# PSUM bank placement of the attention projection, the semaphore waits around it, and the tensor engine's entry into the first query front

A Trainium2 kernel in raw Bass, reviewed for correctness before it was run.

## The reference

~~~python
import numpy as np
import jax
import jax.numpy as jnp
def _softmax(x, axis=-1):
    return jax.nn.softmax(x, axis=axis)
def _gelu(x):
    return jax.nn.gelu(x, approximate=True)
def _silu(x):
    return jax.nn.silu(x)
def _sigmoid(x):
    return jax.nn.sigmoid(x)
def _layernorm(x, axis=-1, eps=1e-05):
    m = jnp.mean(x, axis=axis, keepdims=True)
    v = jnp.var(x, axis=axis, keepdims=True)
    return (x - m) / jnp.sqrt(v + eps)
def _scatter_add(tgt, idx, src, axis=0):
    return tgt.at[idx].add(src)
def _segment_sum(src, seg, n):
    return jax.ops.segment_sum(src, seg, n)
kernel_name = 'mk_adj_ffn_d1_adj_r2_e08331'
def setup_inputs(seed: int=0):
    np.random.seed(seed)
    _w = jnp.asarray
    def _rec_inputs():
        import jax
        import jax.numpy as jnp
        _gk = jax.random.key(seed)
        x = -0.0002928 + 1 * jax.random.normal(jax.random.fold_in(_gk, 1), (16, 512, 128), jnp.float32)
        _a = jax.random.bernoulli(jax.random.fold_in(_gk, 2), 0.0078125, (16, 512, 512))
        _a = jnp.logical_or(_a, jnp.swapaxes(_a, -1, -2))
        _a = jnp.logical_or(_a, jnp.eye(512, dtype=bool))
        adj = _a.astype(jnp.int32)
        return (x, adj)
    x, adj = _rec_inputs()
    def _L0_gnn_setup():
        import jax, jax.numpy as jnp
        import numpy as np
        key = jax.random.key(seed)
        k1, k2, k3, k4 = jax.random.split(key, 4)
        B, N, F, U = (8, 1024, 128, 128)
        x = jax.random.normal(k1, (B, N, F), dtype=jnp.float32)
        adj = jax.random.randint(k2, (B, N, N), 0, 2, dtype=jnp.int32)
        W_msg = jax.random.normal(k3, (F, U), dtype=jnp.float32) / np.sqrt(F)
        W_upd = jax.random.normal(k4, (F, U), dtype=jnp.float32) / np.sqrt(F)
        bias = jnp.zeros((U,), dtype=jnp.float32)
        return {'x': x, 'adj': adj, 'W_msg': W_msg, 'W_upd': W_upd, 'bias': bias}
    _L0_gnn_all = _L0_gnn_setup()
    _L0_gnn_in = {k: v for k, v in _L0_gnn_all.items() if k in ('W_msg', 'W_upd', 'bias')}
    del _L0_gnn_all
    def _L0_ffn_setup():
        import jax, jax.numpy as jnp
        import numpy as np
        DIM = 128
        HEADS = 8
        NUM_KEYS = 128
        NUM_KV = NUM_KEYS ** 2
        PK_TOPK = 16
        FINAL_TOPK = 16
        DIM_KEY = DIM // 2
        P = 2
        def _pk(x, Wq_pk, pk_keys):
            b, n, _ = x.shape
            q = (x @ Wq_pk).reshape(b, n, P, HEADS, DIM_KEY).transpose(2, 0, 1, 3, 4)
            sim = jnp.einsum('pbnhd,pkhd->pbnhk', q, pk_keys)
            scores, idx = jax.lax.top_k(sim, PK_TOPK)
            idx0 = idx[0]
            idx1 = idx[1] * NUM_KEYS
            index = (idx0[..., :, None] + idx1[..., None, :]).reshape(b, n, HEADS, PK_TOPK * PK_TOPK)
            score = (scores[0][..., :, None] + scores[1][..., None, :]).reshape(b, n, HEADS, PK_TOPK * PK_TOPK)
            final_scores, pk_idx = jax.lax.top_k(score, FINAL_TOPK)
            final_indices = jnp.take_along_axis(index, pk_idx, axis=-1)
            final_scores = jax.nn.softmax(final_scores, axis=-1)
            return (final_scores, final_indices)
        key = jax.random.key(seed)
        ks = jax.random.split(key, 7)
        b, n = (2, 512)
        std = 0.02
        x = jax.random.normal(ks[0], (b, n, DIM), dtype=jnp.float32)
        Wq_pk = jax.random.normal(ks[1], (DIM, P * HEADS * DIM_KEY), dtype=jnp.float32) * std
        pk_keys = jax.random.normal(ks[2], (P, NUM_KEYS, HEADS, DIM_KEY), dtype=jnp.float32) * std
        Wq = jax.random.normal(ks[3], (DIM, HEADS * DIM), dtype=jnp.float32) * std
        keys_table = jax.random.normal(ks[4], (NUM_KV * HEADS, DIM), dtype=jnp.float32) * std
        values_table = jax.random.normal(ks[5], (NUM_KV * HEADS, DIM), dtype=jnp.float32) * std
        Wo = jax.random.normal(ks[6], (DIM * HEADS, DIM), dtype=jnp.float32) * std
        return {'x': x, 'Wq_pk': Wq_pk, 'pk_keys': pk_keys, 'Wq': Wq, 'keys_table': keys_table, 'values_table': values_table, 'Wo': Wo}
    _L0_ffn_all = _L0_ffn_setup()
    _L0_ffn_in = {k: v for k, v in _L0_ffn_all.items() if k in ('Wq_pk', 'pk_keys', 'Wq', 'keys_table', 'values_table', 'Wo')}
    del _L0_ffn_all
    return {'x': x, 'adj': adj, 'L0_gnn_W_msg': _L0_gnn_in['W_msg'], 'L0_gnn_W_upd': _L0_gnn_in['W_upd'], 'L0_gnn_bias': _L0_gnn_in['bias'], 'L0_ffn_Wq_pk': _L0_ffn_in['Wq_pk'], 'L0_ffn_pk_keys': _L0_ffn_in['pk_keys'], 'L0_ffn_Wq': _L0_ffn_in['Wq'], 'L0_ffn_keys_table': _L0_ffn_in['keys_table'], 'L0_ffn_values_table': _L0_ffn_in['values_table'], 'L0_ffn_Wo': _L0_ffn_in['Wo']}
def reference(x, adj, L0_gnn_W_msg, L0_gnn_W_upd, L0_gnn_bias, L0_ffn_Wq_pk, L0_ffn_pk_keys, L0_ffn_Wq, L0_ffn_keys_table, L0_ffn_values_table, L0_ffn_Wo):
    import jax
    import jax.numpy as jnp
    def _L0_gnn_ref(x, adj, W_msg, W_upd, bias):
        import jax, jax.numpy as jnp
        import numpy as np
        a = adj.astype(x.dtype)
        h = jnp.einsum('bnf,fu->bnu', x, W_msg)
        msg_sum = jnp.einsum('bij,biu->bju', a, h)
        deg = jnp.sum(a, axis=1)
        messages = jnp.where(deg[..., None] > 0, msg_sum / jnp.maximum(deg, 1.0)[..., None], 0.0)
        out = jnp.einsum('bnf,fu->bnu', x, W_upd) + messages + bias
        return jax.nn.relu(out)
    def _L0_ffn_ref(x, Wq_pk, pk_keys, Wq, keys_table, values_table, Wo):
        import jax, jax.numpy as jnp
        import numpy as np
        DIM = 128
        HEADS = 8
        NUM_KEYS = 128
        NUM_KV = NUM_KEYS ** 2
        PK_TOPK = 16
        FINAL_TOPK = 16
        DIM_KEY = DIM // 2
        P = 2
        def _pk(x, Wq_pk, pk_keys):
            b, n, _ = x.shape
            q = (x @ Wq_pk).reshape(b, n, P, HEADS, DIM_KEY).transpose(2, 0, 1, 3, 4)
            sim = jnp.einsum('pbnhd,pkhd->pbnhk', q, pk_keys)
            scores, idx = jax.lax.top_k(sim, PK_TOPK)
            idx0 = idx[0]
            idx1 = idx[1] * NUM_KEYS
            index = (idx0[..., :, None] + idx1[..., None, :]).reshape(b, n, HEADS, PK_TOPK * PK_TOPK)
            score = (scores[0][..., :, None] + scores[1][..., None, :]).reshape(b, n, HEADS, PK_TOPK * PK_TOPK)
            final_scores, pk_idx = jax.lax.top_k(score, FINAL_TOPK)
            final_indices = jnp.take_along_axis(index, pk_idx, axis=-1)
            final_scores = jax.nn.softmax(final_scores, axis=-1)
            return (final_scores, final_indices)
        b, n, d = x.shape
        q = (x @ Wq).reshape(b, n, HEADS, DIM) * DIM ** (-0.5)
        kv_scores, indices = _pk(x, Wq_pk, pk_keys)
        offsets = jnp.arange(HEADS, dtype=indices.dtype) * NUM_KV
        ind = indices + offsets[None, None, :, None]
        k = jnp.einsum('bnhk,bnhkd->bnhd', kv_scores, keys_table[ind])
        v = jnp.einsum('bnhk,bnhkd->bnhd', kv_scores, values_table[ind])
        sim = jnp.einsum('bihd,bjhd->bhij', q, k)
        neg = -jnp.finfo(sim.dtype).max
        causal = jnp.tril(jnp.ones((n, n), dtype=bool))
        sim = jnp.where(causal, sim, neg)
        attn = jax.nn.softmax(sim, axis=-1)
        out = jnp.einsum('bhij,bjhd->bhid', attn, v)
        out = out.transpose(0, 2, 1, 3).reshape(b, n, HEADS * DIM)
        return out @ Wo
    x = x + _L0_gnn_ref(_layernorm(x, axis=-1), adj, L0_gnn_W_msg, L0_gnn_W_upd, L0_gnn_bias)
    x = x + _L0_ffn_ref(_layernorm(x, axis=-1), L0_ffn_Wq_pk, L0_ffn_pk_keys, L0_ffn_Wq, L0_ffn_keys_table, L0_ffn_values_table, L0_ffn_Wo)
    return x
_drawn_inputs = setup_inputs
def setup_inputs(seed=0):
    import zlib
    import numpy as np
    out = dict(_drawn_inputs(seed))
    spreads = {'L0_gnn_bias': (0.0, 0.1)}
    factors = {'L0_ffn_Wq_pk': 8.0,
     'L0_ffn_pk_keys': 8.0,
     'L0_ffn_Wq': 64.0,
     'L0_ffn_keys_table': 64.0,
     'L0_ffn_values_table': 8.0,
     'L0_ffn_Wo': 8.0}
    for name, (base, spread) in spreads.items():
        noise = np.random.default_rng([zlib.crc32(name.encode()), seed]).standard_normal(out[name].shape)
        drawn = base * np.exp(spread * noise) if base else spread * noise
        out[name] = jnp.asarray(drawn.astype(out[name].dtype))
    for name, factor in factors.items():
        out[name] = (out[name] * factor).astype(out[name].dtype)
    return out
~~~

## The kernel before

This version failed with a data race:

~~~text
PsumBankConflict: PSUM bank conflict (core 0): Activation READ(front_ps0) and the earlier PE WRITE(front_ps0) both use PSUM bank 0, partitions 0-31, and nothing orders them: the earlier instruction is PE instruction #46 and engine Activation is only synchronized with PE instructions through #44. Two engines may not access one 2048-byte PSUM bank within the same 32-partition quadrant at the same time, reads included and whether or not their bytes overlap (here partitions 0-127 on PE and 0-127 on Activation): the bank is one single-ported RAM per partition and the hardware does not arbitrate. On trn2 the NEFF runs to completion and NRT reports TRAINIUM_NC_ERROR_TYPE_PSUM_COLLISION (NRT_EXEC_COMPLETED_WITH_ERR, code 1004), a colliding read can return corrupted data and a colliding Activation or DVE write is mostly dropped; measured for every pairing of a PE write, an Activation read or write and a DVE read or write in one block, clean across quadrants and across banks. Order the two with a semaphore wait, or put them on different banks. (neuron-cc's scheduler fences such pairs, in a pass concourse does not run; Tile serializes the accesses to each PSUM bank.)
Prior Instruction I-996 :  PE Matmult out=[dt.float32@front_ps0_set+256:[[512, 128], [1, 256]]] in=[dt.float32@w_sim_set:[[2048, 128], [1, 256]], dt.float32@x2nT_set+128:[[512, 128], [1, 128]]] start_tensor_calc=True stop_tensor_calc=True tile_size=(128, 128) tile_position=(0, 0)  update:S[sim_ready]++1
[cut]
~~~

~~~python
from concourse import bass, mybir
from concourse.alu_op_type import AluOpType as ALU
F32 = mybir.dt.float32
U32 = mybir.dt.uint32
I32 = mybir.dt.int32
ACT = mybir.ActivationFunctionType
AX = mybir.AxisListType
P = 128
B, N, D = 16, 512, 128
T = N // P
H = 8
SIDES, NKEYS, DKEY = 2, 128, 64
TOPK = 16
ROWS = NKEYS * NKEYS
STEPS = B * H
RUN = [TOPK // (i + 1) for i in range(TOPK)]
START = [sum(RUN[:i]) for i in range(TOPK)]
NCAND = sum(RUN)
GROUPS = []
for _i in range(TOPK):
    if GROUPS and RUN[GROUPS[-1][0]] == RUN[_i]:
        GROUPS[-1][1] += 1
    else:
        GROUPS.append([_i, 1])
LOWEST = -3.4e38
EPS = 1e-5
SCALE = float(D) ** -0.5
def program(nc, x, adj, w_msg, w_upd, bias, wqpk_t, keys_t, wq, table, wo, out):
    def sb(name, shape, dt=F32):
        return nc.alloc_sbuf_tensor(name, shape, dt)
    def pb(name):
        return nc.alloc_psum_tensor(name, [P, 512], F32)
    sem = nc.alloc_semaphore
    w_hu = sb("w_hu", [P, 2 * D])
    bias_all = sb("bias_all", [P, D])
    wqpk_sb = sb("wqpk_sb", [DKEY, SIDES * H * D])
    keys_sb = sb("keys_sb", [DKEY, SIDES * H * NKEYS])
    w_sim = sb("w_sim", [P, H * SIDES * NKEYS])
    wq_sb = sb("wq_sb", [P, H * D])
    wq_head = sb("wq_head", [P, D])
    wo_sb = sb("wo_sb", [P, H, D])
    ident = sb("ident", [P, P])
    mask = sb("mask", [P, N])
    iota_i = sb("iota_i", [P, NCAND], I32)
    iota_f = sb("iota_f", [P, NCAND])
    head_row = sb("head_row", [P, H])
    x_in = sb("x_in", [P, T, D])
    adj_i = sb("adj_i", [P, T, N], I32)
    adj_f = sb("adj_f", [P, T, N])
    stats = sb("stats", [P, T, 6])
    meanvar = sb("meanvar", [P, T, 2])
    var = sb("var", [P, T])
    sd = sb("sd", [P, T])
    rstd = sb("rstd", [P, T])
    rstd2 = sb("rstd2", [P, T])
    xn = sb("xn", [P, T, D])
    xnT = sb("xnT", [P, N])
    hu = sb("hu", [P, T, 2 * D + 1])
    deg = sb("deg", [P, T])
    degpos = sb("degpos", [P, T])
    upd = sb("upd", [P, T, D])
    x2 = sb("x2", [P, T, D])
    x2nT = sb("x2nT", [P, N])
    sim = sb("sim", [P, T, SIDES * NKEYS])
    sim_rest = sb("sim_rest", [P, 2 * SIDES, NKEYS])
    top_v = sb("top_v", [P, T, SIDES, TOPK])
    top_i = sb("top_i", [P, T, SIDES, TOPK], U32)
    top_f = sb("top_f", [P, T, SIDES, TOPK])
    cand = sb("cand", [P, T, NCAND])
    cand_rest = sb("cand_rest", [P, T, NCAND])
    cand_row = sb("cand_row", [P, T, NCAND])
    best = sb("best", [P, T, TOPK])
    place = sb("place", [P, T, TOPK], U32)
    onehot = sb("onehot", [P, T, TOPK, NCAND])
    gap = sb("gap", [P, T, TOPK])
    wexp = sb("wexp", [P, T, TOPK])
    wsum = sb("wsum", [P, T])
    rows = [sb(f"rows{i}", [P, T * TOPK], U32) for i in range(2)]
    wts = [sb(f"wts{i}", [P, T, TOPK]) for i in range(2)]
    qT = [sb(f"qT{i}", [P, N]) for i in range(2)]
    got = [sb(f"got{t}", [P, TOPK, 2 * D]) for t in range(T)]
    diag = [sb(f"diag{i}", [P, TOPK, P]) for i in range(2)]
    kv = sb("kv", [P, T, 2 * D])
    keyT = sb("keyT", [P, N])
    neg = sb("neg", [P, N])
    neg_max = sb("neg_max", [P, 1])
    prob = sb("prob", [P, N])
    prob_sum = sb("prob_sum", [P, 1])
    prob_inv = sb("prob_inv", [P, 1])
    probT = sb("probT", [P, N])
    headT = sb("headT", [P, P])
    acc = sb("acc", [P, T, D])
    fin = sb("fin", [P, T, D])
    front_ps = [pb("front_ps0"), pb("front_ps1")]
    comb_ps = [pb("comb_ps0"), pb("comb_ps1")]
    score_ps = pb("score_ps")
    probT_ps = pb("probT_ps")
    small_ps = pb("small_ps")
    const_ps = pb("const_ps")
    keyT_ps, headT_ps, proj_ps = (small_ps[:, i * P:(i + 1) * P] for i in range(3))
    ident_ps = const_ps[:, 0:P]
    wts_loaded = sem("wts_loaded")
    x_loaded, adj_loaded, out_stored = sem("x_loaded"), sem("adj_loaded"), sem("out_stored")
    zeroed, consts = sem("zeroed"), sem("consts")
    setup_ps, setup_sb, setup_v = sem("setup_ps"), sem("setup_sb"), sem("setup_v")
    x_used, adj_cast = sem("x_used"), sem("adj_cast")
    var_ready, sd_ready = sem("var_ready"), sem("sd_ready")
    xn_ready, xnT_ready, xnT_copied = sem("xn_ready"), sem("xnT_ready"), sem("xnT_copied")
    hu_ready, hu_copied, msg_ready = sem("hu_ready"), sem("hu_copied"), sem("msg_ready")
    wq_ready, q_ready, q_copied = sem("wq_ready"), sem("q_ready"), sem("q_copied")
    sim_ready, sim_copied, sim_used = sem("sim_ready"), sem("sim_copied"), sem("sim_used")
    gap_ready, wexp_ready, rows_ready = sem("gap_ready"), sem("wexp_ready"), sem("rows_ready")
    gathered = [sem(f"gathered{t}") for t in range(T)]
    diag_ready, combined, kv_copied = sem("diag_ready"), sem("combined"), sem("kv_copied")
    keyT_ready, keyT_copied = sem("keyT_ready"), sem("keyT_copied")
    scored, neg_ready, prob_ready = sem("scored"), sem("neg_ready"), sem("prob_ready")
    probT_ready, probT_copied = sem("probT_ready"), sem("probT_copied")
    headT_ready, headT_copied = sem("headT_ready"), sem("headT_copied")
    projected, added, fin_ready = sem("projected"), sem("added"), sem("fin_ready")
    chain = sem("chain")
    held = sem("held")
    def schedule(eng, setup, gnn, front, step):
        setup()
        gnn(0)
        front(0, 0, 0)
        with eng.Fori(0, B - 1) as b:
            with eng.Fori(0, H // 2 - 1) as i:
                step(b, i * 2, 0)
                step(b, i * 2 + 1, 1)
            step(b, H - 2, 0, gnn_too=True)
            step(b, H - 1, 1, last_head=True)
        with eng.Fori(0, H // 2 - 1) as i:
            step(B - 1, i * 2, 0)
            step(B - 1, i * 2 + 1, 1)
        step(B - 1, H - 2, 0)
        step(B - 1, H - 1, 1, last_head=True, last=True)
    block_ctx = nc.Block()
    block = block_ctx.__enter__()
    @block.sync
    def _(sp):
        def load_x(b):
            sp.dma_start(x_in[:, :, :], x[b].rearrange("(t p) d -> p t d", p=P)).then_inc(x_loaded, 16)
        def load_adj(b):
            sp.dma_start(adj_i[:, :, :], adj[b].rearrange("(t p) j -> p t j", p=P)).then_inc(adj_loaded, 16)
        def store(b):
            sp.dma_start(out[b].rearrange("(t p) d -> p t d", p=P), fin[:, :, :]).then_inc(out_stored, 16)
        load_x(0)
        load_adj(0)
        sp.dma_start(w_hu[:, 0:D], w_msg).then_inc(wts_loaded, 16)
        sp.dma_start(w_hu[:, D:2 * D], w_upd).then_inc(wts_loaded, 16)
        sp.dma_start(bias_all[:, :], bias.partition_broadcast(P)).then_inc(wts_loaded, 16)
        sp.dma_start(wqpk_sb[:, :], wqpk_t).then_inc(wts_loaded, 16)
        sp.dma_start(keys_sb[:, :], keys_t).then_inc(wts_loaded, 16)
        sp.dma_start(wq_sb[:, :], wq).then_inc(wts_loaded, 16)
        sp.dma_start(wo_sb[:, :, :], wo.rearrange("(h d) n -> d h n", d=D)).then_inc(wts_loaded, 16)
        with sp.Fori(0, B - 1) as b:
            sp.wait_ge(x_used, b + 1)
            load_x(b + 1)
            sp.wait_ge(adj_cast, b + 1)
            load_adj(b + 1)
            sp.wait_ge(fin_ready, (b + 1) * T)
            store(b)
        sp.wait_ge(fin_ready, B * T)
        store(B - 1)
        sp.wait_ge(out_stored, B * 16)
    @block.gpsimd
    def _(pool):
        pool.memset(ident[:, :], 0.0).then_inc(zeroed, 1)
        pool.memset(mask[:, :], 0.0).then_inc(zeroed, 1)
        pool.iota(iota_i[:, :], pattern=[[1, NCAND]], base=0, channel_multiplier=0).then_inc(consts, 1)
        pool.wait_ge(zeroed, 2)
        pool.affine_select(out=ident[:, :], in_=ident[:, :], compare_op=ALU.not_equal, fill=1.0, base=0,
                           pattern=[[-1, P]], channel_multiplier=1).then_inc(consts, 1)
        pool.affine_select(out=mask[:, :], in_=mask[:, :], compare_op=ALU.is_ge, fill=LOWEST, base=N - P,
                           pattern=[[-1, N]], channel_multiplier=1).then_inc(consts, 1)
        def step(s, par, first=False):
            pool.wait_ge(rows_ready, s + 1)
            pool.sem_inc(held, 1)
            for t in range(T):
                if not first:
                    pool.wait_ge(combined, s * T + (t + 1 - T))
                    pool.sem_inc(held, 1)
                for k in range(TOPK):
                    pool.indirect_dma_start(
                        out=got[t][:, k, :], out_offset=None, in_=table,
                        in_offset=bass.IndirectOffsetOnAxis(ap=rows[par][:, t * TOPK + k:t * TOPK + k + 1], axis=0),
                    ).then_inc(gathered[t], 16)
        step(0, 0, first=True)
        with pool.Fori(0, (STEPS - 2) // 2) as i:
            step(i * 2 + 1, 1)
            step(i * 2 + 2, 0)
        step(STEPS - 1, 1)
    @block.tensor
    def _(pe):
        def setup():
            pe.wait_ge(wts_loaded, 7 * 16)
            pe.wait_ge(consts, 3)
            for g in range(SIDES * H // 4):
                if g >= 2:
                    pe.wait_ge(setup_sb, g - 1)
                for j in range(4):
                    c = (g * 4 + j) * P
                    last = pe.matmul(front_ps[g % 2][:, j * P:(j + 1) * P], wqpk_sb[:, c:c + P],
                                     keys_sb[:, c:c + P], start=True, stop=True)
                last.then_inc(setup_ps, 1)
            pe.wait_ge(setup_sb, SIDES * H // 4)
            pe.wait_ge(setup_v, 1)
        def transpose_xn(n):
            pe.wait_ge(xn_ready, n + 1)
            for t in range(T):
                last = pe.transpose(front_ps[0][:, t * P:(t + 1) * P], xn[:, t, :], ident[:, :])
            last.then_inc(xnT_ready, 1)
        def gnn(b):
            if not isinstance(b, int):
                pe.wait_ge(q_copied, b * H)
                pe.wait_ge(sim_copied, b * H * 2)
            transpose_xn(b * 2)
            for i in range(2):
                if i == 0:
                    pe.wait_ge(xnT_copied, b * 2 + 1)
                for t in (2 * i, 2 * i + 1):
                    last = pe.matmul(front_ps[1 - i][:, (t % 2) * 2 * D:(t % 2 + 1) * 2 * D],
                                     xnT[:, t * P:(t + 1) * P], w_hu[:, :], start=True, stop=True)
                last.then_inc(hu_ready, 1)
            pe.wait_ge(adj_cast, b + 1)
            for i in range(2):
                pe.wait_ge(hu_copied, b * 2 + 2)
                for t in (2 * i, 2 * i + 1):
                    for j in range(T):
                        last = pe.matmul(front_ps[1 - i][:, (t % 2) * 2 * D:(t % 2) * 2 * D + D + 1],
                                         adj_f[:, j, t * P:(t + 1) * P], hu[:, j, 0:D + 1],
                                         start=(j == 0), stop=(j == T - 1))
                last.then_inc(msg_ready, 1)
            transpose_xn(b * 2 + 1)
        def front(b, h, par, first_head=False):
            f = b * H + h
            if first_head:
                pe.wait_ge(xnT_copied, b * 2 + 2)
            for i in range(2):
                if i == 0:
                    pe.wait_ge(q_copied, f)
                else:
                    pe.wait_ge(sim_copied, f * 2)
                for t in (2 * i, 2 * i + 1):
                    last = pe.matmul(front_ps[i][:, (t % 2) * 256:(t % 2 + 1) * 256], x2nT[:, t * P:(t + 1) * P],
                                     w_sim[:, bass.ds(h * 256, 256)], start=True, stop=True)
                last.then_inc(sim_ready, 1)
            pe.wait_ge(wq_ready, f + 1)
            pe.wait_ge(sim_copied, f * 2 + 1)
            pe.matmul(front_ps[0][:, :], wq_head[:, :], x2nT[:, :], start=True, stop=True).then_inc(q_ready, 1)
        def step(b, h, par, gnn_too=False, last_head=False, last=False):
            s = b * H + h
            if last_head and not last:
                front(b + 1, 0, 1 - par, first_head=True)
            elif not last:
                front(b, h + 1, 1 - par)
            def combine(t, k0, k1):
                if k0 == 0:
                    pe.wait_ge(gathered[t], s * (TOPK * 16) + TOPK * 16)
                    pe.wait_ge(diag_ready, s * T + t + 1)
                for k in range(k0, k1):
                    last = pe.matmul(comb_ps[t % 2][:, 0:2 * D], diag[t % 2][:, k, :], got[t][:, k, :],
                                     start=(k == 0), stop=(k == TOPK - 1))
                if k1 == TOPK:
                    last.then_inc(combined, 1)
            def key_transpose(t):
                pe.wait_ge(kv_copied, s * T + t + 1)
                pe.transpose(keyT_ps, kv[:, t, 0:D], ident[:, :]).then_inc(keyT_ready, 1)
            def scores(t):
                if t == 0:
                    pe.wait_ge(q_copied, s + 1)
                pe.wait_ge(keyT_copied, s * T + t + 1)
                pe.matmul(score_ps[:, 0:(t + 1) * P], qT[par][:, t * P:(t + 1) * P], keyT[:, 0:(t + 1) * P],
                          start=True, stop=True).then_inc(scored, 1)
            def prob_transpose(t):
                pe.wait_ge(prob_ready, s * T + t + 1)
                for j in range(t + 1):
                    last = pe.transpose(probT_ps[:, j * P:(j + 1) * P], prob[:, j * P:(j + 1) * P], ident[:, :])
                last.then_inc(probT_ready, 1)
            def values(t):
                pe.wait_ge(probT_copied, s * T + t + 1)
                for j in range(t + 1):
                    last = pe.matmul(headT_ps, kv[:, j, D:2 * D], probT[:, j * P:(j + 1) * P],
                                     start=(j == 0), stop=(j == t))
                last.then_inc(headT_ready, 1)
            def project(t):
                pe.wait_ge(headT_copied, s * T + t + 1)
                pe.wait_ge(added, s * T + t)
                pe.matmul(proj_ps, headT[:, :], wo_sb[:, bass.ds(h, 1), :].rearrange("p a n -> p (a n)"),
                          start=True, stop=True).then_inc(projected, 1)
            stages = (key_transpose, scores, prob_transpose, values, project)
            cuts = (0, 3, 5, 10, 13, TOPK)
            combine(0, 0, TOPK)
            for t in range(1, T):
                for stage, k0, k1 in zip(stages, cuts, cuts[1:]):
                    combine(t, k0, k1)
                    stage(t - 1)
                if t == 2 and gnn_too:
                    gnn(b + 1)
            for stage in stages:
                stage(T - 1)
        schedule(pe, setup, gnn, front, step)
    @block.scalar
    def _(act):
        def copy(dst, src, scale=1.0):
            return act.activation(dst, src, ACT.Copy, scale=scale)
        def setup():
            for g in range(SIDES * H // 4):
                act.wait_ge(setup_ps, g + 1)
                copy(w_sim[:, g * 512:(g + 1) * 512], front_ps[g % 2][:, :]).then_inc(setup_sb, 1)
        def root(n):
            act.wait_ge(var_ready, n + 1)
            act.activation(sd[:, :], var[:, :], ACT.Sqrt).then_inc(sd_ready, 1)
        def gnn(b):
            act.wait_ge(adj_loaded, b * 16 + 16)
            copy(adj_f[:, :, :], adj_i[:, :, :]).then_inc(adj_cast, 1)
            root(b * 2)
            act.wait_ge(xnT_ready, b * 2 + 1)
            copy(xnT[:, :], front_ps[0][:, :]).then_inc(xnT_copied, 1)
            for i in range(2):
                act.wait_ge(hu_ready, b * 2 + i + 1)
                ps = front_ps[1 - i][:, :].rearrange("p (t c) -> p t c", t=2)
                copy(hu[:, 2 * i:2 * i + 2, 0:D], ps[:, :, 0:D])
                copy(hu[:, 2 * i:2 * i + 2, D + 1:], ps[:, :, D:2 * D]).then_inc(hu_copied, 1)
            root(b * 2 + 1)
            act.wait_ge(xnT_ready, b * 2 + 2)
            copy(x2nT[:, :], front_ps[0][:, :]).then_inc(xnT_copied, 1)
        def front(b, h, par, first=False):
            f = b * H + h
            act.wait_ge(q_ready, f)
            act.sem_inc(held, 1)
            copy(wq_head[:, :], wq_sb[:, bass.ds(h * D, D)]).then_inc(wq_ready, 1)
            for i in range(2):
                act.wait_ge(sim_ready, f * 2 + i + 1)
                if not first:
                    act.wait_ge(sim_used, f * 2 + (i - 1))
                copy(sim[:, 2 * i:2 * i + 2, :], front_ps[i][:, :]).then_inc(sim_copied, 1)
            act.wait_ge(q_ready, f + 1)
            copy(qT[par][:, :], front_ps[0][:, :], scale=SCALE).then_inc(q_copied, 1)
        def weights(f):
            act.wait_ge(gap_ready, f + 1)
            act.activation(wexp[:, :, :], gap[:, :, :], ACT.Exp).then_inc(wexp_ready, 1)
        def first_front(b, h, par):
            front(b, h, par, first=True)
            weights(b * H + h)
        def step(b, h, par, gnn_too=False, last_head=False, last=False):
            s = b * H + h
            if last_head and not last:
                front(b + 1, 0, 1 - par)
            elif not last:
                front(b, h + 1, 1 - par)
            def take_kv(t):
                act.wait_ge(combined, s * T + t + 1)
                copy(kv[:, t, :], comb_ps[t % 2][:, 0:2 * D]).then_inc(kv_copied, 1)
            def take_keyT(t):
                act.wait_ge(keyT_ready, s * T + t + 1)
                copy(keyT[:, t * P:(t + 1) * P], keyT_ps).then_inc(keyT_copied, 1)
            def exponent(t):
                act.wait_ge(neg_ready, s * T + t + 1)
                act.activation(prob[:, 0:(t + 1) * P], neg[:, 0:(t + 1) * P], ACT.Exp, bias=neg_max[:, :],
                               scale=-1.0, accum_out=prob_sum[:, :]).then_inc(prob_ready, 1)
            def take_probT(t):
                act.wait_ge(probT_ready, s * T + t + 1)
                copy(probT[:, 0:(t + 1) * P], probT_ps[:, 0:(t + 1) * P]).then_inc(probT_copied, 1)
            def take_headT(t):
                act.wait_ge(headT_ready, s * T + t + 1)
                copy(headT[:, :], headT_ps).then_inc(headT_copied, 1)
            def attend(t):
                take_keyT(t)
                exponent(t)
                take_probT(t)
                take_headT(t)
            for t in range(T):
                if t:
                    attend(t - 1)
                take_kv(t)
                if t == 1 and not last:
                    weights(s + 1)
                if t == 2 and gnn_too:
                    gnn(b + 1)
            attend(T - 1)
        schedule(act, setup, gnn, first_front, step)
    @block.vector
    def _(dve):
        count = [0]
        def link(instruction):
            instruction.then_inc(chain, 1)
            count[0] += 1
            return count[0]
        def after(n):
            dve.wait_ge(chain, n)
        def restart():
            after(count[0])
            dve.sem_clear(chain)
            count[0] = 0
        def setup():
            dve.wait_ge(consts, 3)
            dve.tensor_copy(ident_ps, ident[:, :])
            dve.tensor_copy(iota_f[:, :], iota_i[:, :])
            for h in range(H):
                dve.memset(head_row[:, h:h + 1], float(h * ROWS))
            n = link(dve.memset(hu[:, :, D:D + 1], 1.0))
            after(n)
            dve.sem_inc(setup_v, 1)
            restart()
        def layernorm(src, n):
            for t in range(T):
                a = link(dve.bn_stats(stats[:, t, :], src[:, t, :]))
            for t in range(T):
                after(a - T + 1 + t)
                c = link(dve.bn_aggr(meanvar[:, t, :], stats[:, t, :]))
            after(c)
            dve.tensor_scalar(var[:, :], meanvar[:, :, 1], EPS, None, ALU.add).then_inc(var_ready, 1)
            dve.wait_ge(sd_ready, n + 1)
            after(link(dve.reciprocal(rstd[:, :], sd[:, :])))
            after(link(dve.tensor_tensor(rstd2[:, :], rstd[:, :], rstd[:, :], ALU.mult)))
            after(link(dve.tensor_tensor(rstd2[:, :], rstd2[:, :], var[:, :], ALU.mult)))
            after(link(dve.tensor_scalar(rstd2[:, :], rstd2[:, :], -0.5, 1.5, ALU.mult, ALU.add)))
            after(link(dve.tensor_tensor(rstd[:, :], rstd[:, :], rstd2[:, :], ALU.mult)))
            for t in range(T):
                a = link(dve.tensor_scalar(xn[:, t, :], src[:, t, :], meanvar[:, t, 0:1], rstd[:, t:t + 1],
                                           ALU.subtract, ALU.mult))
            after(a)
            dve.sem_inc(xn_ready, 1)
        def gnn(b):
            restart()
            dve.wait_ge(x_loaded, b * 16 + 16)
            dve.sem_inc(held, 1)
            layernorm(x_in, b * 2)
            for i in range(2):
                dve.wait_ge(msg_ready, b * 2 + i + 1)
                ps = front_ps[1 - i][:, :].rearrange("p (t c) -> p t c", t=2)
                d, g = deg[:, 2 * i:2 * i + 2], degpos[:, 2 * i:2 * i + 2]
                a = link(dve.tensor_scalar(d, ps[:, :, D], 1.0, None, ALU.max))
                c = link(dve.tensor_scalar(g, ps[:, :, D], 0.0, None, ALU.is_gt))
                after(a)
                after(link(dve.reciprocal(d, d)))
                after(link(dve.tensor_tensor(d, d, g, ALU.mult)))
                for t in (2 * i, 2 * i + 1):
                    a = link(dve.scalar_tensor_tensor(upd[:, t, :], ps[:, t % 2, 0:D], deg[:, t:t + 1],
                                                      hu[:, t, D + 1:], ALU.mult, ALU.add))
            after(a)
            after(link(dve.tensor_tensor(upd[:, :, :], upd[:, :, :],
                                         bias_all[:, :].unsqueeze(1).broadcast_to([P, T, D]), ALU.add)))
            after(link(dve.scalar_tensor_tensor(x2[:, :, :], upd[:, :, :], 0.0, x_in[:, :, :], ALU.max, ALU.add)))
            dve.sem_inc(x_used, 1)
            if isinstance(b, int):
                link(dve.tensor_copy(acc[:, :, :], x2[:, :, :]))
            layernorm(x2, b * 2 + 1)
        def rank(f, i):
            dve.wait_ge(sim_copied, f * 2 + i + 1)
            dve.sem_inc(held, 1)
            lanes = [(2 * i + u, p, 2 * u + p) for u in range(2) for p in range(SIDES)]
            full = [sim[:, t, p * NKEYS:(p + 1) * NKEYS] for t, p, _ in lanes]
            rest = [sim_rest[:, r, :] for _, _, r in lanes]
            for n in range(5):
                for (t, p, r), src, left in zip(lanes, full, rest):
                    v, ix = top_v[:, t, p, :], top_i[:, t, p, :]
                    if n:
                        after(count[0] - len(lanes) + 1)
                    if n == 0:
                        link(dve.max(v[:, 0:8], src))
                    if n == 1:
                        link(dve.max_index(ix[:, 0:8], v[:, 0:8], src))
                    if n == 2:
                        link(dve.match_replace(left, v[:, 0:8], src, LOWEST))
                    if n == 3:
                        link(dve.max(v[:, 8:16], left))
                    if n == 4:
                        link(dve.max_index(ix[:, 8:16], v[:, 8:16], left))
            after(count[0])
            dve.sem_inc(sim_used, 1)
        def choose(f, h, par):
            a = link(dve.tensor_copy(top_f[:, :, 0, :], top_i[:, :, 0, :]))
            c = link(dve.tensor_scalar(top_f[:, :, 1, :], top_i[:, :, 1, :], float(NKEYS),
                                       head_row[:, bass.ds(h, 1)], ALU.mult, ALU.add))
            for dst, src in ((cand, top_v), (cand_row, top_f)):
                for i, n in GROUPS:
                    w = RUN[i]
                    if src is top_f:
                        after(c)
                    o = dst[:, :, START[i]:START[i] + n * w].rearrange("p t (a w) -> p t a w", a=n)
                    link(dve.tensor_tensor(o, src[:, :, 0, i:i + n].unsqueeze(3).broadcast_to([P, T, n, w]),
                                           src[:, :, 1, 0:w].unsqueeze(2).broadcast_to([P, T, n, w]), ALU.add))
            after(count[0])
            for n in range(5):
                for t in range(T):
                    if n:
                        after(count[0] - T + 1)
                    v, ix = best[:, t, :], place[:, t, :]
                    if n == 0:
                        link(dve.max(v[:, 0:8], cand[:, t, :]))
                    if n == 1:
                        link(dve.max_index(ix[:, 0:8], v[:, 0:8], cand[:, t, :]))
                    if n == 2:
                        link(dve.match_replace(cand_rest[:, t, :], v[:, 0:8], cand[:, t, :], LOWEST))
                    if n == 3:
                        link(dve.max(v[:, 8:16], cand_rest[:, t, :]))
                    if n == 4:
                        link(dve.max_index(ix[:, 8:16], v[:, 8:16], cand_rest[:, t, :]))
                if n == 3:
                    after(count[0])
                    dve.tensor_tensor(gap[:, :, :], best[:, :, :], best[:, :, 0:1].broadcast_to([P, T, TOPK]),
                                      ALU.subtract).then_inc(gap_ready, 1)
            after(count[0])
            flat = onehot[:, :, :, :].rearrange("p t k c -> p (t k) c")
            n = T * TOPK
            after(link(dve.tensor_tensor(
                flat, place[:, :, :].rearrange("p t k -> p (t k)").unsqueeze(2).broadcast_to([P, n, NCAND]),
                iota_f[:, :].unsqueeze(1).broadcast_to([P, n, NCAND]), ALU.is_equal)))
            after(link(dve.tensor_tensor(onehot[:, :, :, :], onehot[:, :, :, :],
                                         cand_row[:, :, :].unsqueeze(2).broadcast_to([P, T, TOPK, NCAND]), ALU.mult)))
            with nc.allow_low_precision(reason="the sum of one row number and zeros"):
                dve.tensor_reduce(rows[par][:, :], flat, AX.X, ALU.add).then_inc(rows_ready, 1)
            dve.wait_ge(wexp_ready, f + 1)
            after(link(dve.tensor_reduce(wsum[:, :], wexp[:, :, :], AX.X, ALU.add)))
            after(link(dve.reciprocal(wsum[:, :], wsum[:, :])))
            after(link(dve.tensor_tensor(wts[par][:, :, :], wexp[:, :, :],
                                         wsum[:, :].unsqueeze(2).broadcast_to([P, T, TOPK]), ALU.mult)))
        def first_front(b, h, par):
            rank(b * H + h, 0)
            rank(b * H + h, 1)
            choose(b * H + h, h, par)
            restart()
        def step(b, h, par, gnn_too=False, last_head=False, last=False):
            s = b * H + h
            restart()
            def weigh(t):
                if t >= 2:
                    dve.wait_ge(combined, s * T + t - 1)
                dve.tensor_tensor(diag[t % 2][:, :, :], ident_ps.unsqueeze(1).broadcast_to([P, TOPK, P]),
                                  wts[par][:, t, :].unsqueeze(2).broadcast_to([P, TOPK, P]),
                                  ALU.mult).then_inc(diag_ready, 1)
            def negate(t):
                dve.wait_ge(scored, s * T + t + 1)
                dve.sem_inc(held, 1)
                n = (t + 1) * P
                dve.tensor_tensor_reduce(out=neg[:, 0:n], in0=score_ps[:, 0:n], in1=mask[:, N - n:N], scale=-1.0,
                                         scalar=-LOWEST, op0=ALU.add, op1=ALU.min,
                                         accum_out=neg_max[:, :]).then_inc(neg_ready, 1)
            def add(t):
                dve.wait_ge(prob_ready, s * T + t + 1)
                a = link(dve.reciprocal(prob_inv[:, :], prob_sum[:, :]))
                dve.wait_ge(projected, s * T + t + 1)
                after(a)
                if last_head:
                    if t == 0:
                        dve.wait_ge(out_stored, b * 16)
                    a = link(dve.scalar_tensor_tensor(fin[:, t, :], proj_ps, prob_inv[:, :], acc[:, t, :],
                                                      ALU.mult, ALU.add))
                    after(a)
                    dve.sem_inc(fin_ready, 1)
                    dve.sem_inc(added, 1)
                    if not last:
                        link(dve.tensor_copy(acc[:, t, :], x2[:, t, :]))
                else:
                    a = link(dve.scalar_tensor_tensor(acc[:, t, :], proj_ps, prob_inv[:, :], acc[:, t, :],
                                                      ALU.mult, ALU.add))
                    after(a)
                    dve.sem_inc(added, 1)
            weigh(0)
            weigh(1)
            if not last:
                rank(s + 1, 0)
            negate(0)
            add(0)
            weigh(2)
            if not last:
                rank(s + 1, 1)
                choose(s + 1, 0 if last_head else h + 1, 1 - par)
            negate(1)
            add(1)
            if gnn_too:
                gnn(b + 1)
            weigh(3)
            negate(2)
            add(2)
            negate(3)
            add(3)
        schedule(dve, setup, gnn, first_front, step)
    block_ctx.__exit__(None, None, None)
def kernel(x, adj, L0_gnn_W_msg, L0_gnn_W_upd, L0_gnn_bias, L0_ffn_Wq_pk, L0_ffn_pk_keys, L0_ffn_Wq,
           L0_ffn_keys_table, L0_ffn_values_table, L0_ffn_Wo):
    import numpy as np
    import concourse.bacc as bacc
    from concourse.bass_utils import run_bass_kernel_spmd as run
    c = np.ascontiguousarray
    wqpk = np.asarray(L0_ffn_Wq_pk).reshape(D, SIDES, H, DKEY)
    keys = np.asarray(L0_ffn_pk_keys)
    arrays = {
        "x": c(x), "adj": c(adj), "w_msg": c(L0_gnn_W_msg), "w_upd": c(L0_gnn_W_upd), "bias": c(L0_gnn_bias),
        "wqpk_t": c(wqpk.transpose(3, 2, 1, 0).reshape(DKEY, H * SIDES * D)),
        "keys_t": c(keys.transpose(3, 2, 0, 1).reshape(DKEY, H * SIDES * NKEYS)),
        "wq": c(L0_ffn_Wq),
        "table": c(np.concatenate([np.asarray(L0_ffn_keys_table), np.asarray(L0_ffn_values_table)], axis=1)),
        "wo": c(L0_ffn_Wo),
    }
    nc = bacc.Bacc("TRN2", target_bir_lowering=False, num_devices=1)
    args = [nc.dram_tensor(f"in_{n}", a.shape, mybir.dt.from_np(a.dtype), kind="ExternalInput").ap()
            for n, a in arrays.items()]
    out = nc.dram_tensor("out", (B, N, D), F32, kind="ExternalOutput").ap()
    program(nc, *args, out)
    r = run(nc, [{f"in_{n}": a for n, a in arrays.items()}], core_ids=[0])
    return np.asarray(r.results[0]["out"])
~~~

## The change

The change moves the output projection out of the bank shared with the key and head transposes, into the bank of the probability transpose. The wait on `added` moves up to `prob_transpose`, the first writer of the new bank, so that the vector engine has read the previous projection before the tensor engine writes there again. A `first_front` wrapper makes the tensor engine's first front wait until the scalar engine has copied `x2nT` out of `front_ps[0]`. The rest of the hand-synchronised five-engine pipeline stays as it was.

~~~diff
--- before.py
+++ after.py
@@ -96,9 +96,10 @@
     score_ps = pb("score_ps")
     probT_ps = pb("probT_ps")
     small_ps = pb("small_ps")
     const_ps = pb("const_ps")
-    keyT_ps, headT_ps, proj_ps = (small_ps[:, i * P:(i + 1) * P] for i in range(3))
+    keyT_ps, headT_ps = (small_ps[:, i * P:(i + 1) * P] for i in range(2))
+    proj_ps = probT_ps[:, 0:D]
     ident_ps = const_ps[:, 0:P]
     wts_loaded = sem("wts_loaded")
     x_loaded, adj_loaded, out_stored = sem("x_loaded"), sem("adj_loaded"), sem("out_stored")
     zeroed, consts = sem("zeroed"), sem("consts")
@@ -273,8 +274,9 @@
                 pe.matmul(score_ps[:, 0:(t + 1) * P], qT[par][:, t * P:(t + 1) * P], keyT[:, 0:(t + 1) * P],
                           start=True, stop=True).then_inc(scored, 1)
             def prob_transpose(t):
                 pe.wait_ge(prob_ready, s * T + t + 1)
+                pe.wait_ge(added, s * T + t)
                 for j in range(t + 1):
                     last = pe.transpose(probT_ps[:, j * P:(j + 1) * P], prob[:, j * P:(j + 1) * P], ident[:, :])
                 last.then_inc(probT_ready, 1)
             def values(t):
@@ -284,9 +286,8 @@
                                      start=(j == 0), stop=(j == t))
                 last.then_inc(headT_ready, 1)
             def project(t):
                 pe.wait_ge(headT_copied, s * T + t + 1)
-                pe.wait_ge(added, s * T + t)
                 pe.matmul(proj_ps, headT[:, :], wo_sb[:, bass.ds(h, 1), :].rearrange("p a n -> p (a n)"),
                           start=True, stop=True).then_inc(projected, 1)
             stages = (key_transpose, scores, prob_transpose, values, project)
             cuts = (0, 3, 5, 10, 13, TOPK)
@@ -298,9 +299,11 @@
                 if t == 2 and gnn_too:
                     gnn(b + 1)
             for stage in stages:
                 stage(T - 1)
-        schedule(pe, setup, gnn, front, step)
+        def first_front(b, h, par):
+            front(b, h, par, first_head=True)
+        schedule(pe, setup, gnn, first_front, step)
     @block.scalar
     def _(act):
         def copy(dst, src, scale=1.0):
             return act.activation(dst, src, ACT.Copy, scale=scale)
~~~

## The check

The check is the build for the chip, then a run in the instruction-level simulator with its race detector on. The run must end, and the outputs must be finite and agree with the reference within bounds. The ways it can end:

A. it passes
B. a data race: two accesses to the same memory (SBUF, PSUM or DRAM) that nothing orders, a PSUM bank conflict among them
C. a semaphore race: a wait that different increments can meet, or an increment or clear that is not ordered with a wait and can change what the wait sees
D. deadlock or hang: instructions wait on each other for ever, whether the build finds the cycle, the simulator stops, or the run times out
E. NaN or inf turns up in an output or on the way
F. wrong values: finite, but they differ from the reference by more than the check allows
G. a read of memory that was never written or still holds another tile's data, or an access out of bounds
H. the build refuses the kernel: no space, an operand or instruction that the hardware rules do not allow, or a check of the builder such as low-precision accumulation
I. the chip stops the program with an error

## The review, before the run

**The reported conflict.** ACT reads `front_ps[0]` into `x2nT` after `xnT_ready` reaches 2. PE's first front now runs with `first_head=True`, so it waits `xnT_copied >= 2` before writing that bank. Closed. Later batches already passed this flag.

**`probT_ps`, now shared by three engines.**
- PE's transposes for tile t wait `added >= s*T + t`, so DVE's read of the previous `proj_ps` is done.
- `values(t)` waits `probT_copied` before `project(t)` writes, so ACT's read is done.
- DVE reads after `projected`.
- The earlier wait cannot deadlock. DVE runs `add(t-1)` before `negate(t)`, and `prob_ready` for t depends on `negate(t)`.

**Other banks.**
- `small_ps` is now PE and ACT only. `scores` waits `keyT_copied` and `project` waits `headT_copied`. Safe.
- `comb_ps`: `key_transpose(t-1)` waits `kv_copied` before `combine(t+1)` reuses the bank. Safe.
- `score_ps`: PE's `prob_ready` wait covers DVE's read transitively. Safe.
- `front_ps` in `gnn` and `front`: `xnT_copied`, `q_copied`, `sim_copied`, `hu_copied` and `xn_ready` cover each reuse. Safe.
- `const_ps` is touched by DVE only.
- Accumulation groups that are open together lie in different banks.

**SBUF reuse.**
- `got[t]` is refilled after `combined`, and `gathered[t]` is awaited at its full 256 per step.
- `rows`, `diag`, `kv`, `keyT`, `prob`, `headT`, `qT`, `sim`, `x_in`, `adj_i` and `fin` each have a direct or transitive wait.

**Layouts and numerics.** The causal mask offset, the 50 candidates, the row formula, the Newton step on `rstd` and the transposed operands agree with the reference. Near-tied top-k picks are a small residual risk.

**DVE's `chain` across loops deserves the least trust.** `restart()` emits `after(count[0])` and then `dve.sem_clear(chain)`. `count` is a Python number fixed when a `Fori` body is traced, but the wait runs on every trip.

Links in an ordinary step:
- two `rank` calls give 40;
- `choose` gives 2 + 14 + 20 + 2 + 3 = 41;
- four `add` calls at 2 each give 8;
- the total is 89.

A `last_head` step that is not `last` also links `dve.tensor_copy(acc[:, t, :], x2[:, t, :])` four times, giving 93.

The inner loop inside the outer `Fori` is traced right after `first_front` restarted, so its first wait is `chain >= 0`. That cannot block.

The second inner loop, for batch `B - 1`, is traced right after the `last_head` step, so its first `restart()` waits `chain >= 93`. Trip 0 finds 93 and passes. The body then ends with an ordinary odd step that leaves 89. Trip 1 (s = 122) waits for 93 while `chain` stays at 89. Only DVE increments `chain`, and DVE is the engine waiting. PE, ACT, Pool and SP then stall behind it. The diff does not touch this code, and the earlier failure came too soon to reach it.

**A second weakness on the same counter.** At each outer back edge the last `acc` copy (t = 3) is linked but not awaited. The next instructions are `wait_ge(chain, 0)` and the clear. The Trainium skill's "PSUM — Partial Sum Buffer" page says semaphore operations run on the sequencer and do not wait for engine completion. The copy's increment can therefore land after the clear and put later waits one ahead. If the checker counts same-engine increments as unordered with a clear, it reports a semaphore race at batch 1, before the hang. If the late increment really lands in the simulation, a DVE data race could show first.

No other endless wait was found. `gathered` reaches 32768, and that immediate already passed the build.

Chances: A 4%, B 10%, C 27%, D 52%, E 1%, F 3%, G 1%, H 1%, I 1%.

Forecast: D.

## The result

The version failed with a semaphore race.

~~~text
SemaphoreRace: DVE (I-3327) clears semaphore 147:chain from 93 to 0 but is not ordered after these increments of it, which may then land after it:
  DVE (I-4356) (incremented it to 93)
~~~

## The repair

A later version passed the same check. Against the failing version:

~~~diff
--- before.py
+++ after.py
@@ -527,7 +527,6 @@
             restart()
         def step(b, h, par, gnn_too=False, last_head=False, last=False):
             s = b * H + h
-            restart()
             def weigh(t):
                 if t >= 2:
                     dve.wait_ge(combined, s * T + t - 1)
@@ -580,6 +579,7 @@
             add(2)
             negate(3)
             add(3)
+            restart()
         schedule(dve, setup, gnn, first_front, step)
     block_ctx.__exit__(None, None, None)
 def kernel(x, adj, L0_gnn_W_msg, L0_gnn_W_upd, L0_gnn_bias, L0_ffn_Wq_pk, L0_ffn_pk_keys, L0_ffn_Wq,
~~~

## Which parts matter

Each of these was run through the same check:

- only the part of the repair at lines 530 to 530 (from `restart()`) of the failing version: failed with a data race ("RaceCondition: Single-core race (core 0) / READ(top_v) without proper synchronization with prior op WRITE(top_v) which is DVE instruction #354, but this READ is only synchronized with DVE instructions through #351. / Prior Instruction I-3342 : DVE Max out=[dt.float32@top_v_set:[[128, 128], [1, 8]]] in=[dt.float32@sim_set:[[1024, 128], [1, 128]]]  update:S[chain]++1")
- only the part of the repair at lines 583 to 583 (from `schedule(dve, setup, gnn, first_front, step)`) of the failing version: passed the check

## Why

The fault is in how DVE's private counter `chain` is cleared across the outer loop's back edge. `restart()` is `after(count[0])` followed by `dve.sem_clear(chain)`. `count` is a Python number, fixed when the loop body is traced, while the wait and the clear run on every trip.

The first `restart()` in the outer loop body stands at the head of the even `step` in the inner loop. It is traced right after `first_front`, which ends in its own `restart()`, so `count[0]` is 0 there. The wait in front of that clear is therefore `chain >= 0`, which orders nothing. When outer trip 0 enters the inner loop this is harmless, because `chain` really is 0.

At the end of outer trip 0 comes the `last_head` step:

- two `rank` calls link 20 each, which makes 40;
- `choose` links 2 + 14 + 20 + 2 + 3 = 41;
- four `add` calls link 3 each, which makes 12: the reciprocal, the `fin` result and `link(dve.tensor_copy(acc[:, t, :], x2[:, t, :]))`.

The total is 93, and the 93rd link is the `acc` copy of t = 3. Nothing between it and the next clear on the back edge waits for it. The loop then branches back and DVE meets `wait_ge(chain, 0)` and the clear. That is the message: `chain` goes "from 93 to 0" and the increment to 93 is not ordered before the clear. The clear's number, I-3327, is lower than the increment's, I-4356, which fits a back edge.

The inner loop's own back edge is not reported. An ordinary `add(3)` ends in `after(a)`, so its last increment has been awaited.

The repair puts `restart()` at the end of `step`. There the traced `count[0]` is the number of links since the last clear, so the wait is for 93 in the `last_head` step and the copy must have counted before the clear. `count` and `chain` are then both 0 at every step boundary, loop entry and back edge. This part alone passed. It is a cure: the missing wait is added, with a value that is right on every trip.

Removing the `restart()` at the head of `step` is not needed; with the new one in place it only repeats a wait for 0 and a clear. Removed alone, it makes things worse. Nothing then clears `chain` at the even and odd steps of an inner loop. From the second trip the waits are met by counts left from the trip before, which accounts for the unsynchronised read of `top_v` in that run.

The lines of the change itself (`proj_ps`, the moved `added` wait, `first_front` on PE) have no part in the race. The earlier version stopped at a PSUM conflict instead.

One thing is not settled. In the second inner loop, the even step's `restart()` is traced after the `last_head` step and waits for 93 on every trip, while an odd step leaves 89. By that arithmetic DVE, the only engine that increments `chain`, would wait for ever on that loop's second trip. The race stopped the run first, so the hang was not run. The end-of-step `restart()` removes it too.

## On a chip

By the code and the skill it can do harm: the PSUM page says the sequencer waits only for earlier instructions to be dispatched, so the copy's increment can land after the clear and release later `after` waits one count early. The VectorE page reports stale reads between consecutive DVE operations without a semaphore, so wrong values are possible. Whether the timing would let it happen here was not run; the possible hang in the last batch rests on the code alone.

## The review in hindsight

The review named the cause and chose another letter. Its "second weakness" gives the exact place: "the last `acc` copy (t = 3) is linked but not awaited. The next instructions are `wait_ge(chain, 0)` and the clear." Its count of 93 matches the message.

The wrong step was the ranking. It wrote "If the checker counts same-engine increments as unordered with a clear" and left that open, then put 52% on the hang and 27% on the race.

Two things on the page favoured the race. The skill passage it cited says a sequencer operation does not wait for an engine instruction's completion, so nothing in the code orders the copy's increment before the clear. And the order of events was already counted: the unguarded clear runs at the first outer back edge, s = 8, whereas the wait for 93 fails at s = 122. A hang that late can be the first failure only if the earlier clear is accepted, so the earlier suspicion had to be closed before forecasting D.

## What to carry to other kernels

When a counter's target is kept in a Python variable during tracing, check every loop entry and back edge: the value traced at the head of a loop body must be right for each path that arrives there, not only for the first. Wait for all outstanding increments before clearing a semaphore, at the place where the traced count is known, which here is the end of the step. For increments on the same engine's compute instructions a wait or an explicit drain is needed too, because a clear on the sequencer does not wait for those instructions to complete. When several faults are found, forecast the one that execution reaches first.
